# A change to a kernel

A Trainium2 kernel in Tile for eight cores. Each change is traced through the code before it is run; then its result is given, and at the end why.

## The inputs

From the reference program:

~~~python
kernel_name = 'mk_adaln_d1_jaxref_r8_e1b811'
~~~

The reference program's inputs, by name, type and shape, before any split over the cores:

~~~text
L0_attn_embeddings: bfloat16 [16, 256, 128]
L0_attn_guidance_trajectories: bfloat16 [64, 128]
L0_ffn_wqkv: bfloat16 [2, 128, 1536]
L0_ffn_q_scale: bfloat16 [2, 64]
L0_ffn_k_scale: bfloat16 [2, 64]
L0_ffn_wo: bfloat16 [2, 512, 128]
L0_ffn_ln_g: bfloat16 [2, 128]
L0_ffn_ln_b: bfloat16 [2, 128]
L0_ffn_w1: bfloat16 [2, 128, 682]
L0_ffn_b1: bfloat16 [2, 682]
L0_ffn_w2: bfloat16 [2, 341, 128]
L0_ffn_b2: bfloat16 [2, 128]
L0_c: bfloat16 [16, 128]
L0_wmod: bfloat16 [128, 768]
~~~

## The kernel

This version passes the check below. Parts that the changes do not touch are left out, as marked.

~~~python
import numpy as np
import ml_dtypes
import concourse.bass as bass
import concourse.tile as tile
from concourse import mybir
FP = mybir.dt.float32
BF = mybir.dt.bfloat16
HF = mybir.dt.float16
ACT = mybir.ActivationFunctionType
ALU = mybir.AluOpType
AX = mybir.AxisListType
B = 2
S = 256
D = 128
H = 8
HID = 341
CH = [(0, 114), (114, 114), (228, 113)]
NEG = -1.0e30
MESH = ("core_a", "core_b", "hbm")
def input_shard_spec():
    return {
        "L0_attn_embeddings": (MESH, None, None),
        "L0_c": (MESH, None),
    }
def _consts():
    cols = {}
    parts = []
    off = 0
    def add(name, a):
        nonlocal off
        a = np.asarray(a, np.float32)
        full = np.zeros((128, a.shape[1]), np.float32)
        full[: a.shape[0]] = a
        cols[name] = (off, a.shape[1])
        parts.append(full)
        off += a.shape[1]
# ... lines 37 to 56 left out
    early = off
    add("blk", r[:, None] // 32 == r[None, :] // 32)
    for q in range(4):
        s_ = np.zeros((128, 128))
        s_[r % 32 == q] = 1
        add("selm%d" % q, s_)
    def ok(i, j):
        return (i >= j) & (i <= j + 64)
# ... lines 65 to 79 left out
    for nm, f in (("tq", np.sqrt(8.0) * sc), ("tk", np.sqrt(8.0) / sc)):
        add(nm, np.tile(np.concatenate([-s_ * f, c * f, s_ * f], 1), (4, 1)))
    add("cen", np.eye(128) - 1.0 / 128)
    add("avg", np.full((128, 128), 1.0 / 128))
    return np.concatenate(parts, 1).astype(np.float16), masks, cols, early, e0
class PB:
    def __init__(self, name, dt=FP):
        self.name, self.dt, self.t, self.left = name, dt, None, 0
LAT = {"PE": 0.2, "DVE": 0.13, "ACT": 0.14, "POOL": 0.16}
class Plan:
    def __init__(self):
        self.ops = []
        self.need = []
        self.avail = {}
    def __call__(self, eng, cost, fn, r=(), w=(), need=0):
        self.ops.append((eng, cost, fn, list(r), list(w)))
        self.need.append(need)
    def solve(self, nbank=8):
        ops = self.ops
        n = len(ops)
        preds = [dict() for _ in range(n)]
        writers, readers = {}, {}
        banks = [[] for _ in range(n)]
        uses = {}
        base = [0.0] * n
        def dep(i, j):
            if i != j:
                a, b = ops[j][0], ops[i][0]
                lat = 0.0 if a == b == "PE" else LAT[a]
                if a != "PE" and b == "PE":
                    lat -= 0.08
                preds[i][j] = max(lat, 0.0)
        for i, (eng, cost, fn, r, w) in enumerate(ops):
            for k in r:
                if k in self.avail:
                    base[i] = max(base[i], self.avail[k])
                for j in writers.get(k, ()):
                    dep(i, j)
                readers.setdefault(k, []).append(i)
            for k in w:
                if isinstance(k, PB):
                    if k not in writers:
                        banks[i].append(k)
                    for j in writers.get(k, ()):
                        dep(i, j)
                rd = readers.pop(k, [])
                for j in rd:
                    dep(i, j)
                if [j for j in rd if j != i]:
                    writers[k] = []
                writers.setdefault(k, []).append(i)
            for k in set(x for x in r + w if isinstance(x, PB)):
                uses[k] = uses.get(k, 0) + 1
        succ = [[] for _ in range(n)]
        for i in range(n):
            for j, l in preds[i].items():
                succ[j].append((i, l))
        prio = [0.0] * n
        for i in range(n - 1, -1, -1):
            prio[i] = ops[i][1] + max([l + prio[k] for k, l in succ[i]], default=0.0)
        left = dict(uses)
        free = [0.0] * nbank
        efree = {"PE": 0.0, "DVE": 0.0, "ACT": 0.0, "POOL": 0.0}
        npred = [len(p) for p in preds]
        rt = list(base)
        ready = {e: [i for i in range(n) if npred[i] == 0 and ops[i][0] == e] for e in efree}
        out = []
        fin = [0.0] * n
        while len(out) < n:
            best = None
            for e, lst in ready.items():
                cand = []
                for i in lst:
                    st = max(rt[i], efree[e])
                    nb = len(banks[i])
                    if nb:
                        nb = max(nb, self.need[i])
                        if len(free) < nb:
                            continue
                        st = max(st, sorted(free)[nb - 1])
                    cand.append((st, i))
                if not cand:
                    continue
                m = min(cand)[0]
                st, i = min(((st, i) for st, i in cand if st <= m + 0.02), key=lambda x: -prio[x[1]])
                if best is None or (st, -prio[i]) < (best[0], -prio[best[1]]):
                    best = (st, i)
            assert best is not None, "no bank order"
            st, i = best
            eng, cost, fn, r, w = ops[i]
            ready[eng].remove(i)
            free.sort()
            del free[: len(banks[i])]
            f = st + cost
            efree[eng] = f
            fin[i] = f
            out.append((st, i))
            for k in set(x for x in r + w if isinstance(x, PB)):
                left[k] -= 1
                if left[k] == 0:
                    free.append(f + 0.15)
            for k, l in succ[i]:
                rt[k] = max(rt[k], f + l)
                npred[k] -= 1
                if npred[k] == 0:
                    ready[ops[k][0]].append(k)
        self.makespan = max(fin)
        self.order = [i for st, i in sorted(out)]
        self.start = dict((i, st) for st, i in out)
        return self.order
def P_(cols):
    return cols / 1200.0
def V_(cols, rate=1.04, ptr=0):
    return 0.065 + cols * rate / 1000.0 + 0.06 * ptr
def A_(cols, psum=True, ptr=0):
    return (0.05 if psum else 0.093) + cols * 0.000833 + 0.093 * ptr
def kernel(tc: tile.TileContext, ins: dict, outs: list) -> None:
    nc = tc.nc
    pe, dve, act, pool = nc.tensor, nc.vector, nc.scalar, nc.gpsimd
    blob, masks, cols, early, e0 = _consts()
    table = nc.inline_tensor(blob, name="const_blob")
# ... lines 201 to 207 left out
    ):
        def SB(name, shape, dt):
            return wp.tile(list(shape), dt, name=name)
# ... lines 211 to 214 left out
        G = SB("G", [64, D], BF)
# ... lines 216 to 224 left out
        def C(name):
            o, n = cols[name]
            return cst[:, o : o + n]
        nrow = 64 + 64 + 128 + 128 + 128 + 682
        rows = SB("rows", [1, 2, nrow], BF)
        o = 0
        ro = {}
        for nm, n in (("q_scale", 64), ("k_scale", 64), ("ln_g", 128), ("ln_b", 128), ("b2", 128), ("b1", 682)):
# ... lines 233 to 235 left out
        wqkv, wqk, wo, w1, w2 = [], [], [], [], []
# ... lines 237 to 260 left out
        def const(name, v, dt=FP, shape=(128, 1)):
            t = SB(name, shape, dt)
            dve.memset(t[:], v)
            return t
        onescol = const("onescol", 1.0, BF)
        ones = const("ones", 1.0, HF, (128, 128))
        eps = const("eps", 1e-5)
        tiny = const("tiny", 6e-20)
        ln256 = const("ln256", float(np.log(256.0)))
        one = const("one", 1.0, BF, (1, 1))
        xT = SB("xT", [128, 2, S], FP)
# ... lines 272 to 281 left out
        O = Plan()
        O.avail = {
            "x": 2.4, "c": 2.8, "wmod": 4.0, "cst0": 4.3, "G": 4.5, "cst1": 4.8, "rows": 8.5, "wqkv0": 6.0, "cst2": 8.2,
            "identb": 8.4, "msk": 8.9, "wo0": 9.6, "w10": 10.0, "w20": 10.6, "wqkv1": 12.0, "wo1": 12.5, "w11": 13.0, "w21": 13.5,
        }
        cpool = [0]
        def T(nm, shape=(128, 2), dt=FP):
            cpool[0] += 1
            return SB("%s_%d" % (nm, cpool[0]), shape, dt)
        def mm(out, l_, r_, start=True, stop=True, **kw):
            pe.matmul(out, l_, r_, start=start, stop=stop, **kw)
        th, den, om = T("th"), T("den"), T("om")
        scs = [T("sc", dt=BF) for _ in range(3)]
        O("ACT", A_(2, False), lambda: act.activation(th[:], cT[:], ACT.Exp, scale=-1.0), ["c"], ["th"])
        O("DVE", V_(2), lambda: dve.tensor_scalar(den[:], th[:], 1.0, None, ALU.add), ["th"], ["den"])
        O("DVE", V_(16), lambda: dve.reciprocal(den[:], den[:]), ["den"], ["den2"])
        O("DVE", V_(2), lambda: dve.tensor_mul(om[:], den[:], cT[:]), ["den2"], ["om0"])
        for q in range(3):
            O("DVE", V_(2), lambda q=q: dve.tensor_copy(scs[q][:], om[:]), ["om%d" % q], ["sc%d" % q])
            if q < 2:
                O("DVE", V_(2), lambda q=q: dve.tensor_sub(om[:], om[:], scs[q][:]), ["sc%d" % q], ["om%d" % (q + 1)])
        p_c = PB("p_c")
        for q in range(3):
            def f(q=q):
                for s in range(6):
                    mm(p_c.t[:, 2 * s : 2 * s + 2], wmod[:, s, :], scs[q][:], q == 0 and s == 0, q == 2, skip_group_check=True)
# ... lines 308 to 310 left out
        O("DVE", V_(12), lambda: dve.tensor_scalar(mod1[:], pcv(), 1.0, None, ALU.add), [p_c], ["mod1"])
        O("DVE", V_(12), lambda: dve.tensor_copy(modT[:], pcv()), [p_c], ["modT"])
        sgn, cgT, ca06 = T("sgn", (128, 2, 2)), T("cgT", (128, 2, 2)), T("ca06")
        O("DVE", V_(4), lambda: dve.tensor_scalar(sgn[:], modT[:, 2:6:3, :], 0.0, None, ALU.is_ge), ["modT"], ["sg0"])
        O("DVE", V_(4), lambda: dve.tensor_scalar(sgn[:], sgn[:], 2.0, -1.0, ALU.mult, ALU.add), ["sg0"], ["sg1"])
        O("DVE", V_(4), lambda: dve.tensor_mul(cgT[:], sgn[:], modT[:, 2:6:3, :]), ["sg1"], ["cg0"])
        O(
            "DVE", V_(4), lambda: dve.scalar_tensor_tensor(cgT[:], cgT[:], 0.25, sgn[:], ALU.max, ALU.mult), ["cg0"], ["cgT"],
        )
        O("DVE", V_(2), lambda: dve.tensor_scalar(ca06[:], mod1[:, 1, :], 0.6, None, ALU.mult), ["mod1"], ["ca06"])
        cg = T("cg", (128, 2, 2, D), HF)
        dgb = T("dgb", (128, 2, D), HF)
        for b in range(2):
# ... lines 324 to 328 left out
                    "DVE", V_(128, 0.26, 1), lambda dg=dg, src=src: dve.tensor_scalar(dg[:], ident, src, None, ALU.mult),
# ... lines 330 to 335 left out
            O(
                "ACT", A_(256), lambda p_m=p_m, b=b: act.copy(
                    cg[:, b, :, :], p_m.t[:, :256].rearrange("p (i d) -> p i d", i=2)
                ), [p_m], [("cg", b)],
# ... lines 340 to 343 left out
        O("DVE", V_(1), lambda: dve.tensor_scalar(gss[:], gss[:], 1e-16, None, ALU.max), ["gss"], ["gss2"])
        O("ACT", A_(1, False), lambda: act.activation(gl[:], gss[:], ACT.Ln), ["gss2"], ["gl"])
        O("ACT", A_(1, False), lambda: act.activation(grs[:], gl[:], ACT.Exp, scale=-0.5), ["gl"], ["grs"])
        O("DVE", V_(128, 0.26, 1), lambda: dve.tensor_scalar(gn[:], G[:], grs[:], None, ALU.mult), ["grs"], ["gn"])
        p_g = PB("p_g", HF)
        O("PE", P_(64), lambda: pe.transpose(p_g.t[:, :64], gn[:], ident[0:64, 0:64]), ["gn", "cst0"], [p_g])
        O("ACT", A_(64), lambda: act.copy(gnT[:], p_g.t[:, :64]), [p_g], ["gnT"])
        O("POOL", 0.5, lambda: pool.tensor_scalar(G4[:, :D], G[:], 0.4, None, ALU.mult), ["G"], ["G4"])
        for l in range(2):
            for j in range(2):
                for g in range(2):
                    O(
                        "POOL", 0.34, lambda l=l, j=j, g=g: pool.tensor_copy(
                            wqk[l][:, j, g, :, :, :], wqkv[l][:, j, 4 * g : 4 * g + 4, :, :].rearrange("k h r e -> k r h e")
                        ), ["wqkv%d" % l], [("wqk", l, j)],
                    )
        p_v = PB("p_v")
        colT = T("colT", (128, 2, 8))
        rep = T("rep", (1, 2, 4, 4, 32), BF)
        b1c = T("b1c", (114, 2, 6))
        for l in range(2):
            for j, nm in ((0, "q_scale"), (2, "k_scale")):
                for hf in range(2):
                    rr = rows[:, l, ro[nm] + 32 * hf : ro[nm] + 32 * hf + 32]
                    O(
                        "POOL", 0.23, lambda l=l, j=j, hf=hf, rr=rr: pool.tensor_copy(
                            rep[:, l, j + hf, :, :], rr[:, None, :].broadcast_to([1, 4, 32])
                        ), ["rows"], ["rep"],
                    )
        def f():
            first = True
            for l in range(2):
                for j in range(4):
                    mm(p_v.t[:, l * 8 + j : l * 8 + j + 1], rep[:, l, j, :, :], one[:], first, True, skip_group_check=True)
                    first = False
                for j, nm in ((4, "ln_g"), (5, "ln_b"), (6, "b2")):
                    mm(
                        p_v.t[:, l * 8 + j : l * 8 + j + 1], rows[:, l, ro[nm] : ro[nm] + 128], one[:], False, True,
                        skip_group_check=True,
                    )
                for hf in range(2):
                    for c, (c0, cn) in enumerate(CH):
                        f0 = ro["b1"] + hf * HID + c0
                        oo = 16 + l * 6 + hf * 3 + c
                        mm(p_v.t[:cn, oo : oo + 1], rows[:, l, f0 : f0 + cn], one[:], False, True, skip_group_check=True)
        O("PE", 1.7, f, ["rep", "rows"], [p_v])
        def f():
            act.copy(colT[:, :, 0:7], p_v.t[:, :16].rearrange("p (l c) -> p l c", l=2)[:, :, 0:7])
            pb = p_v.t[:, 16:28].rearrange("p (l h c) -> p l h c", l=2, h=2)
            bv = b1c.rearrange("p l (h c) -> p l h c", h=2)
            act.copy(bv[:, :, :, 0:2], pb[:114, :, :, 0:2])
            act.copy(bv[:113, :, :, 2:3], pb[:113, :, :, 2:3])
        O("ACT", 0.2, f, [p_v], ["colT"])
        tabs = [T("tab", (128, 2, 2, 512), HF) for l in range(2)]
        for l in range(2):
            for j, nm in ((1, "tk"), (0, "tq")):
                for hf in range(2):
                    src = C(nm)[:, 256:768] if hf == 0 else C(nm)[:, 0:512]
                    O(
                        "DVE", V_(512, 0.26, 1), lambda l=l, j=j, hf=hf, src=src: dve.tensor_scalar(
                            tabs[l][:, j, hf, :], src, colT[:, l, 2 * j + hf : 2 * j + hf + 1], None, ALU.mult
                        ), ["cst2", "colT"], [("tab", l, j, hf)],
                    )
        xn = T("xn", (128, 2, 2, D), HF)
# ... lines 408 to 411 left out
        hn = T("hn", (128, 2, 2, D), HF)
        def layernorm(src, dst, b, tg, keys, bcols):
            st_, mv, t, rs = T("bst", (128, 2, 6)), T("bmv", (128, 2, 2)), T("brl"), T("brs")
            for i in range(2):
                O("DVE", 0.2, lambda i=i: dve.bn_stats(st_[:, i, :], src[:, b, i, :]), keys(i), [(tg, "st", b, i)])
                O("DVE", 0.07, lambda i=i: dve.bn_aggr(mv[:, i, :], st_[:, i, :]), [(tg, "st", b, i)], [(tg, "mv", b)])
            O("ACT", 0.19, lambda: act.activation(t[:], mv[:, :, 1], ACT.Ln, bias=eps[:, 0:1]), [(tg, "mv", b)], [(tg, "l", b)])
            O("ACT", 0.1, lambda: act.activation(rs[:], t[:], ACT.Exp, scale=-0.5), [(tg, "l", b)], [(tg, "rs", b)])
            for i in range(2):
                O(
                    "DVE", bcols, lambda i=i: dve.tensor_scalar(
                        dst[:, b, i, :], src[:, b, i, :], mv[:, i, 0:1], rs[:, i : i + 1], ALU.subtract, ALU.mult
                    ), [(tg, "rs", b), (tg, "mv", b)], [(tg, "n", b, i)],
                )
        def front(b):
            layernorm(x, xn, b, "x", lambda i: ["x"], 0.22)
            xk = [("x", "n", b, 0), ("x", "n", b, 1)]
            p_d, p_dm, p_t = PB("p_d"), PB("p_dm"), PB("p_t")
            d = [C("d0"), C("d1")]
            def f():
                for i in range(2):
                    mm(p_d.t[:, :256], xn[:, b, i, :], d[i], i == 0, i == 1)
            O("PE", P_(512), f, xk + ["cst0"], [p_d])
            sqd, difT = T("sqd", (128, S), BF), T("difT", (128, S), HF)
            m1 = mod1[:, 1, b : b + 1]
            O("ACT", A_(256, True, 1), lambda: act.activation(sqd[:], p_d.t[:, :256], ACT.Square, scale=m1), [p_d, "mod1"], [("sqd", b)])
            O("DVE", V_(256, 1.04, 1), lambda: dve.tensor_scalar(difT[:], p_d.t[:, :256], m1, None, ALU.mult), [p_d, "mod1"], [("difT", b)])
            def f():
                for t in range(2):
                    ts = slice(t * 128, t * 128 + 128)
                    mm(p_dm.t[:, 128 + t : 129 + t], sqd[:, ts], onescol[:])
            O("PE", 0.06, f, [("sqd", b)], [p_dm])
            def f():
                for t in range(2):
                    ts = slice(t * 128, t * 128 + 128)
                    mm(p_dm.t[:, t * 64 : t * 64 + 64], difT[:, ts], gnT[:])
            O("PE", 0.11, f, [("difT", b), "gnT"], [p_dm])
            def f():
                for t in range(2):
                    for i in range(2):
                        mm(p_t.t[:, t * 128 : t * 128 + 128], d[i][:, t * 128 : t * 128 + 128], xn[:, b, i, :], i == 0, i == 1)
# ... lines 453 to 456 left out
            K = lambda *n: [(k, b) for k in n]
            O("DVE", V_(2), lambda: dve.tensor_scalar(msafe[:], mag2(), 1e-18, None, ALU.max), [p_dm], K("msafe"))
            O("DVE", V_(2), lambda: dve.tensor_scalar(val[:], mag2(), 1e-12, None, ALU.is_gt), [p_dm], K("val"))
# ... lines 460 to 464 left out
                "DVE", V_(128), lambda: dve.tensor_reduce(
                    dm[:], p_dm.t[:, :128].rearrange("p (k g) -> p k g", k=2), AX.X, ALU.max, negate=True
                ), [p_dm], K("dm"),
            )
            O("DVE", V_(2), lambda: dve.scalar_tensor_tensor(inv2[:], inv[:], 2.0, val[:], ALU.mult, ALU.mult), K("inv", "val"), K("inv2"))
            O("DVE", V_(2), lambda: dve.tensor_mul(nb[:], dm[:], inv2[:]), K("dm", "inv2"), K("nb"))
# ... lines 471 to 477 left out
            O("DVE", V_(2), lambda: dve.tensor_scalar(t1[:], ex[:], 1.0, None, ALU.add), K("ex"), K("t1"))
            O("DVE", V_(16), lambda: dve.reciprocal(t1[:], t1[:]), K("t1"), K("t2"))
            O("DVE", V_(2), lambda: dve.tensor_scalar(mw[:], t1[:], 2.0, -1.0, ALU.mult, ALU.add), K("t2"), K("mw"))
            O("DVE", V_(2), lambda: dve.scalar_tensor_tensor(alpha[:], mw[:], 0.5, inv2[:], ALU.mult, ALU.mult), K("mw", "inv2"), K("alpha"))
            O("POOL", 0.12, lambda: pool.tensor_copy(z[:, b, :, D : D + 1], mw[:, :, None]), K("mw"), K("z"))
            for t in range(2):
                O(
                    "DVE", V_(128, 1.04, 1), lambda t=t: dve.scalar_tensor_tensor(
                        z[:, b, t, :D], p_t.t[:, t * 128 : t * 128 + 128], alpha[:, t : t + 1], cg[:, b, 0, :], ALU.mult, ALU.mult
                    ), [p_t] + K("alpha", "cg"), K("z"),
# ... lines 488 to 491 left out
                    "DVE", 0.2, lambda t=t: dve.tensor_scalar(
                        eb[:, b, t, :], e[:, b, t, :], esum[:, t : t + 1], mw[:, t : t + 1], ALU.mult, ALU.mult
                    ), K("es", "mw"), K("eb"),
# ... lines 495 to 497 left out
            def f():
                for i in range(2):
                    mm(p_u.t[:64, 0:256], eb[:, b, i, :], w[i], i == 0, i == 1)
            O("PE", P_(512), f, K("eb") + ["cst1"], [p_u])
            U = T("U", (64, 256), HF)
            O("ACT", A_(256), lambda: act.copy(U[:], p_u.t[:64, 0:256]), [p_u], K("U"))
            pv_ = lambda: p_o.t[:, :258].rearrange("p (t d) -> p t d", t=2)
            def f():
                for t in range(2):
                    for i in range(2):
                        mm(pv_()[:, t, :], w[i][:, t * 128 : t * 128 + 128], z[:, b, i, :], t == 0 and i == 0, False, skip_group_check=True)
            O("PE", P_(516), f, K("z") + ["cst1"], [p_o], need=2)
            def f():
                for t in range(2):
                    mm(pv_()[:, t, :], U[:, t * 128 : t * 128 + 128], G4[:], False, True, skip_group_check=True)
            O("PE", P_(258), f, K("U") + ["G4"], [p_o])
            ws, tr = T("ws"), T("tr", (128, 2, D))
            O("DVE", V_(2), lambda: dve.tensor_scalar(ws[:], pv_()[:, :, D], 1e-8, None, ALU.max), [p_o], K("ws"))
# ... lines 516 to 518 left out
                    "DVE", V_(128, 1.04, 1), lambda t=t: dve.scalar_tensor_tensor(
                        tr[:, t, :], pv_()[:, t, :D], ws[:, t : t + 1], cg[:, b, 1, :], ALU.mult, ALU.mult
                    ), [p_o] + K("ws2", "cg"), [("tr", b, t)],
                )
                O("DVE", V_(128), lambda t=t: dve.tensor_add(x1[:, b, t, :], tr[:, t, :], x[:, b, t, :]), [("tr", b, t)], [("x1", b, t)])
# ... lines 524 to 529 left out
            O(
                "DVE", V_(256, 1.04, 2), lambda: dve.tensor_scalar(
                    xsh[0][:64, b, :].rearrange("p (t i) -> p i t", i=2), ph(slice(0, 64)), sc_[:64, :], bi[:64, :], ALU.mult, ALU.add
                ), [p_h], [("xs", 0, b)],
            )
            def f():
                pp_ = ph(slice(64, 128))
                act.activation(
                    xsh[0][64:128, b, 1:256:2], pp_[:, 0, :], ACT.Identity, scale=sc_[64:128, :], bias=bi[64:128, :]
                )
                act.activation(
                    xsh[0][64:128, b, 2:256:2], pp_[:, 1, :127], ACT.Identity, scale=sc_[64:128, :], bias=bi[64:128, :]
                )
            O("ACT", 0.68, f, [p_h], [("xs", 0, b)])
            O(
                "DVE", V_(256, 1.04, 2), lambda: dve.tensor_scalar(
                    xT[:, b, :].rearrange("p (t i) -> p i t", i=2), ph(slice(0, 128)), sc_, bi, ALU.mult, ALU.add
                ), [p_h], [("xT", b)],
            )
        idr = msk[:, 0:128].rearrange("p (a q) -> p a q", a=2)
        mr = msk[:, 128:640].rearrange("p (a t k) -> p a t k", a=2, t=2)
        rot_ = [T("rot", (128, 2, 2, 512), HF) for b in range(2)]
        sq_ = [[T("sq", (128, 2, 512), BF) for j in range(2)] for b in range(2)]
        lss_ = [[T("lss", (128, 512)) for j in range(2)] for b in range(2)]
        rb_ = [[T("rb", (128, 512)) for j in range(2)] for b in range(2)]
        X_ = [[T("X", (128, 2, 512), HF) for j in range(2)] for b in range(2)]
        mAB = [[[T("mAB", (128, 2, 2, 256), HF) for h in range(2)] for j in range(2)] for b in range(2)]
        P__ = [T("P", (128, 4, 512), HF) for b in range(2)]
        on_ = [T("on", (128, 2, H, 64), HF) for b in range(2)]
        oT_ = [T("oT", (128, 4, 256), HF) for b in range(2)]
        mT_ = [T("mT", (128, 128), BF) for b in range(2)]
        def attention(l, b):
            xk = ("xs", 2 * l, b)
            xs = xsh[2 * l][:, b, :]
            rot, P, on, oT, mT = rot_[b], P__[b], on_[b], oT_[b], mT_[b]
            setL = ["setL%d" % l]
            for j in (1, 0):
                sq, lss, rb, X = sq_[b][j], lss_[b][j], rb_[b][j], X_[b][j]
                px = [PB("p_qk") for _ in range(2)]
                for hf in range(2):
                    def f(hf=hf, j=j, px=px):
                        for g in range(2):
                            mm(px[hf].t[:, g * 256 : g * 256 + 256], wqk[l][:, j, g, hf, :, :], xs)
                    O("PE", P_(512), f, [xk, ("wqk", l, j)], [px[hf]], need=3 - hf)
                    O("ACT", A_(512), lambda hf=hf, sq=sq, px=px: act.activation(sq[:, hf, :], px[hf].t[:], ACT.Square), [px[hf]], [("sq", b, j, hf)])
                p_r = PB("p_r")
                for hf in range(2):
                    O(
                        "PE", P_(512), lambda hf=hf, sq=sq, p_r=p_r: mm(p_r.t[:], C("blk"), sq[:, hf, :], hf == 0, hf == 1),
                        [("sq", b, j, hf), "cst2"], [p_r],
                    )
                O(
                    "ACT", A_(512, True, 1), lambda lss=lss, p_r=p_r: act.activation(lss[:], p_r.t[:], ACT.Ln, scale=65536.0, bias=tiny[:, 0:1]),
                    [p_r] + setL, [("lss", b, j)],
                )
                O(
                    "ACT", A_(512, False, 1), lambda lss=lss, rb=rb: act.activation(rb[:], lss[:], ACT.Exp, scale=-0.5, bias=ln256[:, 0:1]),
                    [("lss", b, j)], [("rb", b, j)],
                )
                for hf in range(2):
                    O(
                        "DVE", V_(512), lambda hf=hf, X=X, rb=rb, px=px: dve.scalar_tensor_tensor(
                            X[:, hf, :], rb[:], 1e12, px[hf].t[:], ALU.min, ALU.mult
                        ), [px[hf], ("rb", b, j)], [("X", b, j, hf)],
                    )
                    def f(hf=hf, X=X, j=j):
                        xin = X[:, hf, :].rearrange("p (g t) -> p g t", g=2)
                        tb = tabs[l][:, j, hf, :].rearrange("p (r t) -> p r t", r=2)
                        dve.tensor_tensor(
                            mAB[b][j][hf][:], xin[:, None, :, :].broadcast_to([128, 2, 2, 256]),
                            tb[:, :, None, :].broadcast_to([128, 2, 2, 256]), ALU.mult,
                        )
                    O("DVE", V_(1024, 0.52), f, [("X", b, j, hf), ("tab", l, j, hf)], [("mAB", b, j)])
                O(
                    "DVE", V_(1024, 0.52), lambda j=j: dve.tensor_add(
                        rot[:, j, :, :], mAB[b][j][0].rearrange("p r g t -> p r (g t)"), mAB[b][j][1].rearrange("p r g t -> p r (g t)")
                    ), [("mAB", b, j)], [("rot", b, j)],
                )
            for i, t0 in enumerate((0, 64, 128)):
                p = PB("p_v2")
                O("PE", P_(512), lambda p=p, t0=t0: mm(p.t[:], xs[:, t0 : t0 + 128], wqkv[l][:, 2, :, :, :]), [xk, "wqkv%d" % l], [p])
                O(
                    "ACT", A_(512), lambda p=p, i=i: act.copy(vaug[b][i][:, :, 0:64], p.t.rearrange("p (h d) -> p h d", h=H)),
                    [p], [("vaug", b, i)],
                )
            def rv(j, hh, r, g, t0, n):
                return rot[32 * hh : 32 * hh + 32, j, r, g * 256 + t0 : g * 256 + t0 + n]
            pss = [PB("p_s%d" % hh) for hh in range(4)]
            def f():
                for ab in range(2):
                    for par in range(2):
                        for hh in range(4):
                            hs = slice(32 * hh, 32 * hh + 32)
                            if par == 0:
                                rhs = mr[hs, ab, None, :, :].broadcast_to([32, 2, 2, 128])
                            else:
                                rhs = mr[hs, ab, 1, None, :].broadcast_to([32, 4, 128])
                            mm(
                                pss[hh].t[64 * par : 64 * par + 64, :], idr[hs, ab, :], rhs, ab == 0, False,
                                tile_position=(32 * hh, 64 * par), skip_group_check=True,
                            )
            O("PE", P_(1024) + 0.11, f, [("X", b, 0, 1), ("X", b, 1, 1), "msk"], pss)
            def f():
                for g in range(2):
                    for p_ in range(2):
                        for r in range(2):
                            for par in range(2):
                                for hh in range(4):
                                    k0 = 0 if p_ == 0 else 64 + 64 * par
                                    mm(
                                        pss[hh].t[64 * par : 64 * par + 64, g * 256 + p_ * 128 : g * 256 + p_ * 128 + 128],
                                        rv(0, hh, r, g, 128 * p_ + 64 * par, 64), rv(1, hh, r, g, k0, 128),
                                        False, r == 1, tile_position=(32 * hh, 64 * par), skip_group_check=True,
                                    )
# ... lines 644 to 646 left out
                    "DVE", V_(512), lambda hh=hh: dve.tensor_reduce(
                        mt_in[b][:, 32 * hh : 32 * hh + 4], pss[hh].t.rearrange("p (k n) -> p k n", k=4), AX.X, ALU.max, negate=True
                    ), [pss[hh]], [("mt", b)],
                )
            p_mt = PB("p_mt", BF)
            O("PE", P_(128), lambda: pe.transpose(p_mt.t[:, :128], mt_in[b][:], identb[:]), [("mt", b), "identb"], [p_mt, ("pmt", b)])
            O("DVE", V_(128, 0.52), lambda: dve.tensor_copy(mT[:], p_mt.t[:, :128]), [p_mt], [("mT", b)])
            pst = [PB("p_st%d" % hh) for hh in range(4)]
            def f():
                for ab in range(2):
                    for typ in (1, 0):
                        for hh in range(4):
                            hs = slice(32 * hh, 32 * hh + 32)
                            ov = pst[hh].t.rearrange("p (g w q) -> p g w q", g=2, w=4)
                            w0, nw = (1, 3) if typ else (0, 1)
                            mm(
                                ov[:, :, w0 : w0 + nw, :], mr[hs, ab, typ, :],
                                idr[hs, ab, None, None, :].broadcast_to([32, 2, nw, 64]),
                                ab == 0 and typ == 1, False, tile_position=(32 * hh, 0), skip_group_check=True,
                            )
                for g in range(2):
                    for q0, n, k0 in ((0, 128, 0), (128, 64, 64), (192, 64, 128)):
                        for r in range(2):
                            for hh in range(4):
                                mm(
                                    pst[hh].t[:, g * 256 + q0 : g * 256 + q0 + n], rv(1, hh, r, g, k0, 128), rv(0, hh, r, g, q0, n),
                                    False, False, tile_position=(32 * hh, 0), skip_group_check=True,
                                )
            O("PE", P_(2048) + 0.11, f, [("rot", b, 0), ("rot", b, 1), ("pmt", b)], pst)
            def f():
                for g in range(2):
                    for p_ in range(2):
                        for hh in range(4):
                            hs = slice(32 * hh, 32 * hh + 32)
                            mm(
                                pst[hh].t[:, g * 256 + p_ * 128 : g * 256 + p_ * 128 + 128],
                                C("selm%d" % (2 * g + p_))[hs, :], mT[hs, :],
                                False, True, tile_position=(32 * hh, 0), skip_group_check=True,
                            )
            O("PE", P_(512) + 0.11, f, [("mT", b)], pst)
            for hh in range(4):
                O("ACT", A_(512), lambda hh=hh: act.activation(P[:, hh, :], pst[hh].t[:], ACT.Exp), [pst[hh]], [("P", b)])
            vk = [("vaug", b, i) for i in range(3)]
            for p_ in range(2):
                for g in range(2):
                    p_o = PB("p_o2")
                    def f(p_=p_, g=g, p_o=p_o):
                        for hh in range(4):
                            for par in range(2):
                                ki = 0 if p_ == 0 else 1 + par
                                q0 = g * 256 + 128 * p_ + 64 * par
                                mm(
                                    p_o.t[64 * par : 64 * par + 64, hh * 65 : hh * 65 + 65],
                                    P[:, hh, q0 : q0 + 64], vaug[b][ki][:, 4 * g + hh, :], tile_position=(0, 64 * par),
                                )
# ... lines 702 to 705 left out
                    O(
                        "DVE", V_(256), lambda pv=pv, rd=rd, p_=p_, g=g: dve.tensor_tensor(
                            on[:, p_, 4 * g : 4 * g + 4, :], pv()[:, :, :64], rd[:, :, None].broadcast_to([128, 4, 64]), ALU.mult
                        ), [p_o, ("rd", b, p_, g)], [("on", b, p_, g)],
                    )
            for p_ in range(2):
                p_t = PB("p_ot", HF)
                for g in range(2):
                    def f(p_=p_, p_t=p_t, g=g):
                        for c in range(2 * g, 2 * g + 2):
                            pe.transpose(p_t.t[:, c * 128 : c * 128 + 128], on[:, p_, 2 * c : 2 * c + 2, :], ident)
                    O("PE", P_(256), f, [("on", b, p_, g)], [p_t])
                O(
                    "ACT", A_(512), lambda p_=p_, p_t=p_t: act.copy(
                        oT[:, :, 128 * p_ : 128 * p_ + 128], p_t.t[:, :512].rearrange("p (c t) -> p c t", c=4)
                    ), [p_t], [("oT", b, p_)],
                )
            p_y = PB("p_y")
            for p_ in range(2):
                def f(p_=p_):
                    for c in range(4):
                        ts = slice(128 * p_, 128 * p_ + 128)
                        mm(p_y.t[:, ts], wo[l][:, c, :], oT[:, c, ts], c == 0, c == 3)
                O("PE", P_(512), f, [("oT", b, p_), "wo%d" % l], [p_y])
            dst = xsh[2 * l + 1]
            kd = ("xs", 2 * l + 1, b)
            O("DVE", V_(256), lambda: dve.tensor_add(dst[:64, b, :], xT[:64, b, :], p_y.t[:64, :256]), [p_y, ("xT", b)], [kd])
            O(
                "DVE", V_(256), lambda: dve.tensor_add(dst[64:128, b, 1:], xT[64:128, b, :255], p_y.t[64:128, :255]),
                [p_y, ("xT", b)], [kd],
            )
            O("DVE", V_(256), lambda: dve.tensor_add(xT[:, b, :], xT[:, b, :], p_y.t[:, :256]), [p_y, ("xT", b)], [("xT", b)])
        csq_ = [T("csq", (128, 256), BF) for b in range(2)]
        lnv_ = [T("lnv", (128, 256)) for b in range(2)]
        rst_ = [T("rst", (128, 256)) for b in range(2)]
        h_ = [T("h", (128, 256), HF) for b in range(2)]
        hid_ = [T("hid", (114, 3, 256), HF) for b in range(2)]
        ga_ = [[T("ga", (114, 256), HF) for c in range(3)] for b in range(2)]
        xo_ = [T("xo", (128, 256), HF) for b in range(2)]
        mine = [SB("mine%d" % b, [128, 2 * D], BF) for b in range(2)]
        def ffn_a(l, b):
            xs = xsh[2 * l + 1][:, b, :]
            p_c, p_var = PB("p_cen"), PB("p_var")
            K = lambda *n: [(k, b) for k in n]
            csq, lnv, rst, h = csq_[b], lnv_[b], rst_[b], h_[b]
            O("PE", P_(256), lambda: mm(p_c.t[:, :256], C("cen"), xs), [("xs", 2 * l + 1, b), "cst2"], [p_c], need=2)
            O("ACT", A_(256), lambda: act.activation(csq[:], p_c.t[:, :256], ACT.Square), [p_c], K("csq"))
            O("PE", P_(256), lambda: mm(p_var.t[:, :256], C("avg"), csq[:]), K("csq"), [p_var])
            O("ACT", A_(256, True, 1), lambda: act.activation(lnv[:], p_var.t[:, :256], ACT.Ln, bias=eps[:, 0:1]), [p_var], K("lnv"))
            O("ACT", A_(256, False), lambda: act.activation(rst[:], lnv[:], ACT.Exp, scale=-0.5), K("lnv"), K("rst"))
            O("DVE", V_(256), lambda: dve.tensor_mul(h[:], p_c.t[:, :256], rst[:]), [p_c] + K("rst"), K("h0"))
            O(
                "DVE", V_(256, 0.26, 2), lambda: dve.tensor_scalar(h[:], h[:], colT[:, l, 4:5], colT[:, l, 5:6], ALU.mult, ALU.add),
                K("h0") + ["colT"], K("h"),
            )
        def ffn_b(l, b):
            h, hid = h_[b], hid_[b]
            K = lambda *n: [(k, b) for k in n]
            for c, (c0, cn) in enumerate(CH):
                p_g = PB("p_gg")
                ga = ga_[b][c]
                def f(p_g=p_g, c0=c0, cn=cn):
                    mm(p_g.t[:cn, :256], w1[l][:, HID + c0 : HID + c0 + cn], h[:])
                    mm(p_g.t[:cn, 256:], w1[l][:, c0 : c0 + cn], h[:])
                O("PE", P_(512), f, K("h") + ["w1%d" % l], [p_g])
                O(
                    "ACT", A_(256, True, 1), lambda p_g=p_g, ga=ga, c=c, cn=cn: act.activation(
                        ga[:cn, :], p_g.t[:cn, :256], ACT.Gelu, bias=b1c[:cn, l, 3 + c : 4 + c]
                    ), [p_g, "setG%d" % l], [("ga", b, c), ("gelu", l)],
                )
                O(
                    "DVE", V_(256, 1.04, 1), lambda p_g=p_g, ga=ga, c=c, cn=cn: dve.scalar_tensor_tensor(
                        hid[:cn, c, :], p_g.t[:cn, 256:], b1c[:cn, l, c : c + 1], ga[:cn, :], ALU.add, ALU.mult
                    ), [p_g, ("ga", b, c)], [("hid", b, c)],
                )
            p_y = PB("p_y2")
            for c, (c0, cn) in enumerate(CH):
                O(
                    "PE", P_(256), lambda c=c, cn=cn: mm(p_y.t[:, :256], w2[l][:cn, c, :], hid[:cn, c, :], c == 0, c == 2),
                    [("hid", b, c), "w2%d" % l], [p_y],
                )
            if l == 0:
                dst = xsh[2]
                kd = ("xs", 2, b)
                O(
                    "DVE", V_(256, 1.04, 1), lambda: dve.scalar_tensor_tensor(
                        dst[:64, b, :], p_y.t[:64, :256], colT[:64, l, 6:7], xT[:64, b, :], ALU.add, ALU.add
                    ), [p_y, ("xT", b)], [kd],
                )
                O(
                    "DVE", V_(256, 1.04, 1), lambda: dve.scalar_tensor_tensor(
                        dst[64:128, b, 1:], p_y.t[64:128, :255], colT[64:128, l, 6:7], xT[64:128, b, :255], ALU.add, ALU.add
                    ), [p_y, ("xT", b)], [kd],
                )
                O(
                    "DVE", V_(256, 1.04, 1), lambda: dve.scalar_tensor_tensor(
                        xT[:, b, :], p_y.t[:, :256], colT[:, l, 6:7], xT[:, b, :], ALU.add, ALU.add
                    ), [p_y, ("xT", b)], [("xT", b)],
                )
                return
            xo = xo_[b]
            O(
                "DVE", V_(256, 1.04, 1), lambda: dve.scalar_tensor_tensor(
                    xo[:], p_y.t[:, :256], colT[:, l, 6:7], xT[:, b, :], ALU.add, ALU.add
                ), [p_y, ("xT", b)], K("xo"),
            )
            p_z = PB("p_z")
            O("DVE", V_(128, 0.26, 1), lambda: dve.tensor_scalar(dgb[:, b, :], ident, cgT[:, 1, b : b + 1], None, ALU.mult), ["cgT"], K("dgb"))
            def f():
                for i in range(2):
                    mm(p_z.t[:, 128 * i : 128 * i + 128], xo[:, i:256:2], dgb[:, b, :])
            O("PE", P_(256), f, K("xo", "dgb"), [p_z])
            O(
                "DVE", V_(256), lambda: dve.tensor_add(
                    mine[b][:], p_z.t[:, :256], x1[:, b, :, :].rearrange("p i d -> p (i d)")
                ), [p_z], K("mine"),
            )
        for b in range(2):
            front(b)
        for l in range(2):
            for b in range(2):
                attention(l, b)
                ffn_a(l, b)
            O(
                "ACT", 1.28, lambda: act.preload_act_table_set("gelu_and_others"),
                [("rst", 0), ("rst", 1)], ["setG%d" % l],
            )
            for b in range(2):
                ffn_b(l, b)
            if l == 0:
                O("ACT", 1.28, lambda: act.preload_act_table_set("natural_log_exp_and_others"), [("gelu", 0)], ["setL1"])
        order = O.solve()
        print("PLAN", O.makespan)
        ET = mybir.EngineType
        with tc.manual_schedule(engines={ET.PE, ET.DVE, ET.Activation, ET.Pool}):
            for i in order:
                eng, cost, fn, r, w = O.ops[i]
                for k in w:
                    if isinstance(k, PB) and k.t is None:
                        k.t = pp.tile([128, 512 if k.dt == FP else 1024], k.dt, tag="s", name=k.name, bufs=8)
                fn()
        every = SB("every", [128, 2, 8, 2 * D], BF)
        with tc.collective(replica_groups=[list(range(8))], shared_outs=[every[:]], sems=2) as cc:
            for b in range(2):
# ... lines 850 to 856 left out
~~~

## The check

Each version is built for the chip and then run in the instruction-level simulator with its race detector on. The run must end, and the outputs must be finite and agree with the reference within bounds. A version can fail by a data race, a semaphore race, a deadlock, NaN or inf, wrong values, a read of memory that it has not written, or a refusal by the build. The simulator fills memory that was never written with NaN and refuses most reads of bytes that still belong to an earlier tile. Tile gives a tile its slot at its first write; tiles of one tag take their slots in the order in which the code first writes them, while other ready work may be reordered; a deadlock over slots is found when the kernel is built. The race detector takes semaphore waits and drains, with what follows from them, as order. Queue order serves between TensorE's matmuls and transposes, except in the row-tile case below; on another engine it does not order a compute instruction's write after an earlier compute instruction's read, whatever the distance. It also counts as data races, when nothing orders them, two engines on one PSUM bank and 32-partition quadrant, reads included; two matmuls from different row tiles of one tiling mode into one bank and quadrant; and two Pool instructions in which different Q7 cores both read or both write the same 16 partitions, the cores being counted from each operand's start partition. A wait on an engine's compute instruction covers its earlier compute instructions. Most reads of SBUF or PSUM bytes last written under another tensor's name are refused, padding included.

## Change 1, to the kernel above

~~~diff
--- before.py
+++ after.py
@@ -90,11 +90,17 @@
     def __init__(self):
         self.ops = []
         self.need = []
+        self.aset = []
+        self.tag = []
+        self.cur = None
         self.avail = {}
-    def __call__(self, eng, cost, fn, r=(), w=(), need=0):
+    def __call__(self, eng, cost, fn, r=(), w=(), need=0, aset=None):
         self.ops.append((eng, cost, fn, list(r), list(w)))
         self.need.append(need)
-    def solve(self, nbank=8):
+        self.aset.append(aset)
+        self.tag.append(self.cur)
+    def solve(self, nbank=8, bias=None):
+        bias = bias or {}
         ops = self.ops
         n = len(ops)
         preds = [dict() for _ in range(n)]
@@ -137,6 +143,8 @@
         prio = [0.0] * n
         for i in range(n - 1, -1, -1):
             prio[i] = ops[i][1] + max([l + prio[k] for k, l in succ[i]], default=0.0)
+        prio = [p + bias.get(t, 0.0) for p, t in zip(prio, self.tag)]
+        cur_set = "L"
         left = dict(uses)
         free = [0.0] * nbank
         efree = {"PE": 0.0, "DVE": 0.0, "ACT": 0.0, "POOL": 0.0}
@@ -157,6 +165,8 @@
                         if len(free) < nb:
                             continue
                         st = max(st, sorted(free)[nb - 1])
+                    if e == "ACT" and self.aset[i] not in (None, cur_set):
+                        st += 1.28
                     cand.append((st, i))
                 if not cand:
                     continue
@@ -168,6 +178,8 @@
             st, i = best
             eng, cost, fn, r, w = ops[i]
             ready[eng].remove(i)
+            if eng == "ACT" and self.aset[i]:
+                cur_set = self.aset[i]
             free.sort()
             del free[: len(banks[i])]
             f = st + cost
@@ -370,13 +382,20 @@
                             rep[:, l, j + hf, :, :], rr[:, None, :].broadcast_to([1, 4, 32])
                         ), ["rows"], ["rep"],
                     )
+        lbc = T("lbc", (128, 2), BF)
+        p_l = PB("p_l")
+        def f():
+            for l in range(2):
+                mm(p_l.t[:, l : l + 1], rows[:, l, ro["ln_b"] : ro["ln_b"] + 128], one[:], l == 0, True, skip_group_check=True)
+        O("PE", 0.15, f, ["rows"], [p_l])
+        O("ACT", A_(2), lambda: act.copy(lbc[:], p_l.t[:, 0:2]), [p_l], ["lbc"])
         def f():
             first = True
             for l in range(2):
                 for j in range(4):
                     mm(p_v.t[:, l * 8 + j : l * 8 + j + 1], rep[:, l, j, :, :], one[:], first, True, skip_group_check=True)
                     first = False
-                for j, nm in ((4, "ln_g"), (5, "ln_b"), (6, "b2")):
+                for j, nm in ((4, "ln_g"), (5, "b2")):
                     mm(
                         p_v.t[:, l * 8 + j : l * 8 + j + 1], rows[:, l, ro[nm] : ro[nm] + 128], one[:], False, True,
                         skip_group_check=True,
@@ -385,15 +404,23 @@
                     for c, (c0, cn) in enumerate(CH):
                         f0 = ro["b1"] + hf * HID + c0
                         oo = 16 + l * 6 + hf * 3 + c
-                        mm(p_v.t[:cn, oo : oo + 1], rows[:, l, f0 : f0 + cn], one[:], False, True, skip_group_check=True)
-        O("PE", 1.7, f, ["rep", "rows"], [p_v])
+                        c1 = hf * HID + c0
+                        mm(p_v.t[:cn, oo : oo + 1], rows[:, l, f0 : f0 + cn], one[:], False, False, skip_group_check=True)
+                        mm(p_v.t[:cn, oo : oo + 1], w1[l][:, c1 : c1 + cn], lbc[:, l : l + 1], False, True, skip_group_check=True)
+        O("PE", 2.5, f, ["rep", "rows", "lbc", "w10", "w11"], [p_v])
         def f():
-            act.copy(colT[:, :, 0:7], p_v.t[:, :16].rearrange("p (l c) -> p l c", l=2)[:, :, 0:7])
+            act.copy(colT[:, :, 0:6], p_v.t[:, :16].rearrange("p (l c) -> p l c", l=2)[:, :, 0:6])
             pb = p_v.t[:, 16:28].rearrange("p (l h c) -> p l h c", l=2, h=2)
             bv = b1c.rearrange("p l (h c) -> p l h c", h=2)
             act.copy(bv[:, :, :, 0:2], pb[:114, :, :, 0:2])
             act.copy(bv[:113, :, :, 2:3], pb[:113, :, :, 2:3])
         O("ACT", 0.2, f, [p_v], ["colT"])
+        w1s = [T("w1s", (128, 2 * HID), HF) for l in range(2)]
+        for l in range(2):
+            O(
+                "POOL", 1.9, lambda l=l: pool.tensor_scalar(w1s[l][:], w1[l][:], colT[:, l, 4:5], None, ALU.mult),
+                ["colT", "w1%d" % l], ["w1s%d" % l],
+            )
         tabs = [T("tab", (128, 2, 2, 512), HF) for l in range(2)]
         for l in range(2):
             for j, nm in ((1, "tk"), (0, "tq")):
@@ -562,7 +589,6 @@
             xk = ("xs", 2 * l, b)
             xs = xsh[2 * l][:, b, :]
             rot, P, on, oT, mT = rot_[b], P__[b], on_[b], oT_[b], mT_[b]
-            setL = ["setL%d" % l]
             for j in (1, 0):
                 sq, lss, rb, X = sq_[b][j], lss_[b][j], rb_[b][j], X_[b][j]
                 px = [PB("p_qk") for _ in range(2)]
@@ -580,11 +606,11 @@
                     )
                 O(
                     "ACT", A_(512, True, 1), lambda lss=lss, p_r=p_r: act.activation(lss[:], p_r.t[:], ACT.Ln, scale=65536.0, bias=tiny[:, 0:1]),
-                    [p_r] + setL, [("lss", b, j)],
+                    [p_r], [("lss", b, j)], aset="L",
                 )
                 O(
                     "ACT", A_(512, False, 1), lambda lss=lss, rb=rb: act.activation(rb[:], lss[:], ACT.Exp, scale=-0.5, bias=ln256[:, 0:1]),
-                    [("lss", b, j)], [("rb", b, j)],
+                    [("lss", b, j)], [("rb", b, j)], aset="L",
                 )
                 for hf in range(2):
                     O(
@@ -601,7 +627,7 @@
                         )
                     O("DVE", V_(1024, 0.52), f, [("X", b, j, hf), ("tab", l, j, hf)], [("mAB", b, j)])
                 O(
-                    "DVE", V_(1024, 0.52), lambda j=j: dve.tensor_add(
+                    "POOL", 1.8, lambda j=j: pool.tensor_add(
                         rot[:, j, :, :], mAB[b][j][0].rearrange("p r g t -> p r (g t)"), mAB[b][j][1].rearrange("p r g t -> p r (g t)")
                     ), [("mAB", b, j)], [("rot", b, j)],
                 )
@@ -685,7 +711,7 @@
                             )
             O("PE", P_(512) + 0.11, f, [("mT", b)], pst)
             for hh in range(4):
-                O("ACT", A_(512), lambda hh=hh: act.activation(P[:, hh, :], pst[hh].t[:], ACT.Exp), [pst[hh]], [("P", b)])
+                O("ACT", A_(512), lambda hh=hh: act.activation(P[:, hh, :], pst[hh].t[:], ACT.Exp), [pst[hh]], [("P", b)], aset="L")
             vk = [("vaug", b, i) for i in range(3)]
             for p_ in range(2):
                 for g in range(2):
@@ -751,13 +777,9 @@
             O("PE", P_(256), lambda: mm(p_c.t[:, :256], C("cen"), xs), [("xs", 2 * l + 1, b), "cst2"], [p_c], need=2)
             O("ACT", A_(256), lambda: act.activation(csq[:], p_c.t[:, :256], ACT.Square), [p_c], K("csq"))
             O("PE", P_(256), lambda: mm(p_var.t[:, :256], C("avg"), csq[:]), K("csq"), [p_var])
-            O("ACT", A_(256, True, 1), lambda: act.activation(lnv[:], p_var.t[:, :256], ACT.Ln, bias=eps[:, 0:1]), [p_var], K("lnv"))
-            O("ACT", A_(256, False), lambda: act.activation(rst[:], lnv[:], ACT.Exp, scale=-0.5), K("lnv"), K("rst"))
-            O("DVE", V_(256), lambda: dve.tensor_mul(h[:], p_c.t[:, :256], rst[:]), [p_c] + K("rst"), K("h0"))
-            O(
-                "DVE", V_(256, 0.26, 2), lambda: dve.tensor_scalar(h[:], h[:], colT[:, l, 4:5], colT[:, l, 5:6], ALU.mult, ALU.add),
-                K("h0") + ["colT"], K("h"),
-            )
+            O("ACT", A_(256, True, 1), lambda: act.activation(lnv[:], p_var.t[:, :256], ACT.Ln, bias=eps[:, 0:1]), [p_var], K("lnv"), aset="L")
+            O("ACT", A_(256, False), lambda: act.activation(rst[:], lnv[:], ACT.Exp, scale=-0.5), K("lnv"), K("rst"), aset="L")
+            O("DVE", V_(256), lambda: dve.tensor_mul(h[:], p_c.t[:, :256], rst[:]), [p_c] + K("rst"), K("h"))
         def ffn_b(l, b):
             h, hid = h_[b], hid_[b]
             K = lambda *n: [(k, b) for k in n]
@@ -765,13 +787,13 @@
                 p_g = PB("p_gg")
                 ga = ga_[b][c]
                 def f(p_g=p_g, c0=c0, cn=cn):
-                    mm(p_g.t[:cn, :256], w1[l][:, HID + c0 : HID + c0 + cn], h[:])
-                    mm(p_g.t[:cn, 256:], w1[l][:, c0 : c0 + cn], h[:])
-                O("PE", P_(512), f, K("h") + ["w1%d" % l], [p_g])
+                    mm(p_g.t[:cn, :256], w1s[l][:, HID + c0 : HID + c0 + cn], h[:])
+                    mm(p_g.t[:cn, 256:], w1s[l][:, c0 : c0 + cn], h[:])
+                O("PE", P_(512), f, K("h") + ["w1s%d" % l], [p_g])
                 O(
                     "ACT", A_(256, True, 1), lambda p_g=p_g, ga=ga, c=c, cn=cn: act.activation(
                         ga[:cn, :], p_g.t[:cn, :256], ACT.Gelu, bias=b1c[:cn, l, 3 + c : 4 + c]
-                    ), [p_g, "setG%d" % l], [("ga", b, c), ("gelu", l)],
+                    ), [p_g], [("ga", b, c)], aset="G",
                 )
                 O(
                     "DVE", V_(256, 1.04, 1), lambda p_g=p_g, ga=ga, c=c, cn=cn: dve.scalar_tensor_tensor(
@@ -789,24 +811,24 @@
                 kd = ("xs", 2, b)
                 O(
                     "DVE", V_(256, 1.04, 1), lambda: dve.scalar_tensor_tensor(
-                        dst[:64, b, :], p_y.t[:64, :256], colT[:64, l, 6:7], xT[:64, b, :], ALU.add, ALU.add
+                        dst[:64, b, :], p_y.t[:64, :256], colT[:64, l, 5:6], xT[:64, b, :], ALU.add, ALU.add
                     ), [p_y, ("xT", b)], [kd],
                 )
                 O(
                     "DVE", V_(256, 1.04, 1), lambda: dve.scalar_tensor_tensor(
-                        dst[64:128, b, 1:], p_y.t[64:128, :255], colT[64:128, l, 6:7], xT[64:128, b, :255], ALU.add, ALU.add
+                        dst[64:128, b, 1:], p_y.t[64:128, :255], colT[64:128, l, 5:6], xT[64:128, b, :255], ALU.add, ALU.add
                     ), [p_y, ("xT", b)], [kd],
                 )
                 O(
                     "DVE", V_(256, 1.04, 1), lambda: dve.scalar_tensor_tensor(
-                        xT[:, b, :], p_y.t[:, :256], colT[:, l, 6:7], xT[:, b, :], ALU.add, ALU.add
+                        xT[:, b, :], p_y.t[:, :256], colT[:, l, 5:6], xT[:, b, :], ALU.add, ALU.add
                     ), [p_y, ("xT", b)], [("xT", b)],
                 )
                 return
             xo = xo_[b]
             O(
                 "DVE", V_(256, 1.04, 1), lambda: dve.scalar_tensor_tensor(
-                    xo[:], p_y.t[:, :256], colT[:, l, 6:7], xT[:, b, :], ALU.add, ALU.add
+                    xo[:], p_y.t[:, :256], colT[:, l, 5:6], xT[:, b, :], ALU.add, ALU.add
                 ), [p_y, ("xT", b)], K("xo"),
             )
             p_z = PB("p_z")
@@ -821,19 +843,14 @@
                 ), [p_z], K("mine"),
             )
         for b in range(2):
+            O.cur = (b, 0)
             front(b)
         for l in range(2):
             for b in range(2):
+                O.cur = (b, l + 1)
                 attention(l, b)
                 ffn_a(l, b)
-            O(
-                "ACT", 1.28, lambda: act.preload_act_table_set("gelu_and_others"),
-                [("rst", 0), ("rst", 1)], ["setG%d" % l],
-            )
-            for b in range(2):
                 ffn_b(l, b)
-            if l == 0:
-                O("ACT", 1.28, lambda: act.preload_act_table_set("natural_log_exp_and_others"), [("gelu", 0)], ["setL1"])
         order = O.solve()
         print("PLAN", O.makespan)
         ET = mybir.EngineType
~~~

### Trace

1. The diff in order.
- `Plan.__init__`, `__call__`, `solve`: new lists `aset`, `tag`, a field `cur`, a `bias` argument; priorities gain `bias.get(t, 0.0)`; an ACT candidate of another table set gets `st += 1.28`.
- `lbc` [128,2] BF and the PSUM tile `p_l`: two K=1 matmuls, one ACT copy.
- `p_v`: column 5 becomes b2; each b1 column gets a second matmul from `w1` and `lbc`; the op now reads "lbc", "w10", "w11".
- `colT` copy narrows to 0:6; `w1s[l]` [128,682] HF is written by Pool.
- attention: `setL` gone, `aset="L"` tags added, the `rot` add moves from DVE to Pool.
- `ffn_a`: the affine on `h` is removed. `ffn_b`: `w1s` replaces `w1`, `setG` gone, `aset="G"`, column 6 becomes 5.
- Main loop: `O.cur`; both preloads removed; `ffn_b` follows `ffn_a` per b.

2. Scheduler code. `O.solve()` passes no bias, so `bias or {}` gives an empty dict and every added term is 0.0. `cur_set = "L"` is set before the loop and updated only when an ACT op with a set is chosen. The penalty touches only ACT candidates, and no ACT op opens a PB: each printed PB is first written by a PE op. PE starts follow `efree["PE"]`, so bank grants stay in start order, and a bank returns at `f + 0.15`, later than its last user's start. Sorting by start therefore keeps each last use of a bank ahead of its regrant. Closed for consistency.

3. Does the longer `p_v` wait jam the banks? `avail["w11"]` is 13.5 by position ("w11" is 13.0, "w21" 13.5, so 13.0 holds). `p_v` cannot start before 13.0. `pss` takes four banks after the X ops and waits on `rot`, hence on `tab`, `colT` and `p_v`. If both batches' `pss` held all eight banks before `p_v` got one, the plan would stop at "no bank order". For that, two batches must finish the front and the q/k norm chain, then find eight free banks, ahead of `p_v`. The `p_v` op needs a single bank, and its priority carries tabs, the Pool work and both layers. The front is a long serial chain after constants at 4.3 and 4.8, with X several microseconds later. A jam here is unlikely, though the exact times sit partly in left-out lines.

4. Other bank cycles with ffn now interleaved. `p_cen` uses `need=2` so `p_var` has a place. `p_gg` is freed by `hid`, which needs no further bank. `p_y2` holds one bank while later `p_gg` tiles want one; `p_ot` and `p_y` hold similarly. `pst` reads `("pmt", b)`, so `p_mt` is already placed when four banks go. A standstill would need eight holders all waiting, such as several px pairs plus these. `need=3 - hf` takes px[0] only with three free and px[1] only with two, leaving one after it. The op that takes that last bank may be `p_v2`, which frees itself. A small risk remains and no printed line proves one.

5. `p_l`. First trip l=0: output [128,1], start True, clearing the bank in all four quadrants; l=1 start False finds its column's bit clear and overwrites, as the Trainium skill's PSUM page states. The ACT copy reads exactly columns 0:2, both written. `lbc` is whole before `p_v` reads it, through key "lbc" and Tile's semaphores. The `f` redefined afterwards does not disturb the function object already stored.

6. `p_v` accumulation. The first matmul (l=0, j=0) writes 128 partitions with start True, clearing everything in the bank. Column `oo` = 16 (l=0, hf=0, c=0): the K=1 matmul finds clear bits and overwrites with b1; the K=128 matmul finds set bits and adds. Middle: oo = 16+6+0+1 = 23. Last: oo = 16+6+3+2 = 27, cn = 113, weight columns 341+228 = 569 to 682, inside 682. Both matmuls of a pair share cn, so rounding to quadrants changes nothing. PE matmuls complete in program order, so b1 lands first.

7. Is K=1 then K=128 into one bank a row-tile race? The stated race is between different row tiles of one tiling mode. Here one covers a row strip from partition 0 and the other the whole array; they overlap in rows and are not two tiles of one mode. Front's `p_o` mixes contractions of 128 (`z`) and 64 (`U`, `G4`) the same way in one bank. Not a race by the rule.

8. Column renumbering. Written per l: 0–3, 4 (ln_g), 5 (b2). The copy takes c 0:6 of each 8, so columns 6 and 7 are never read from PSUM. Readers: tabs use 0–3, `w1s` uses 4:5, and all four residual adds use 5:6. No printed reader of 6 remains.

9. Algebra. Formerly `w1.T @ (n*g + b) + b1`. Now `(g*w1).T @ n + (w1.T @ b + b1)`, with `colT[:, l, 4:5]` scaling along the contraction partitions. Both halves get the bias, since `c1 = hf * HID + c0` matches `f0`, and `b1c` 0:3 and 3:6 are read by value and gate as before. `lbc` copies values that were already BF, so it loses nothing; `w1s` adds one fp16 rounding of the weight, small beside a fp16 `h`.

10. Order of `b1c`. Gelu and `hid` do not name "colT", and the removed affine used to carry it. Now the `p_gg` op reads "w1s%d", whose Pool op reads "colT"; the same ACT function wrote `b1c`. The emission order thus holds transitively. Closed.

11. Operand legality. `w1s` is Pool from SBUF to SBUF with a [128,1] fp32 scalar; the `rot` add is Pool on SBUF fp16 tiles, with no PSUM operand. `w1` against BF `lbc`: `w1` already multiplied HF `h`, and `blk` HF with `sq` BF mixes 16-bit types.

12. Pool against Pool. New Pool ops span partitions 0–127 from start 0; `rep`, `wqk`, `G4` and `z` also start at 0, so each core keeps its own sixteen partitions. The WAR on `mAB` between Pool's read and DVE's l=1 write, and on `rot` between PE and Pool, crosses engines and gets Tile's semaphores; the Plan orders them through ("mAB", b, j) and the rot readers.

13. Reuse across layers without the set barriers. `h_[b]`: readers K("h") in `ffn_b` l=0 are popped by the l=1 `tensor_mul`, giving dependencies. `ga`, `hid`, `lnv` and `rst` are keyed with b likewise; `xsh` is indexed by layer. No printed buffer shared between batches relied on `setG` or `setL1`.

14. Missing preloads. The Trainium skill's ScalarE page says a compiler pass puts a load before each activation that needs one. Removing manual preloads costs time, and the formulas are untouched.

15. Space grows by 2×1364 + 4 bytes per partition, small; no sum is needed. The riskiest new access is the add into `p_v[:cn, oo]`, closed by the single start True over 128 partitions and matching cn. What remains is a possible bank standstill in the reordered plan, which nothing printed establishes. The forecast is a pass.

Verdict before the run: it passes the check (chance of passing: 80 in 100).

### Result

The version passed the check.

## Why change 1 passed

A near version read memory that it had not written, or went out of bounds:

~~~text
concourse.bass_interp.WorkerFailure: Worker process crashed during simulation: 1 (exit code 1), 2 (exit code 1), 3 (exit code 1), 4 (exit code 1), 5 (exit code 1), 6 (exit code 1), 7 (exit code 1), 8 (exit code 1)
Worker 1 raised RuntimeError: Attempt to read data for psum tensor p_v_536 (id: 16) accessed memory that's potentially conflicting with
- p_m_468 (line 862, id: 11)
(The other workers' errors are in this exception's `raised`, and on stderr.)
~~~

From that version to this one:

~~~diff
--- before.py
+++ after.py
@@ -396,5 +396,5 @@
                     mm(p_v.t[:, l * 8 + j : l * 8 + j + 1], rep[:, l, j, :, :], one[:], first, True, skip_group_check=True)
                     first = False
-                for j, nm in ((4, "ln_g"), (6, "b2")):
+                for j, nm in ((4, "ln_g"), (5, "b2")):
                     mm(
                         p_v.t[:, l * 8 + j : l * 8 + j + 1], rows[:, l, ro[nm] : ro[nm] + 128], one[:], False, True,
@@ -410,5 +410,5 @@
         O("PE", 2.5, f, ["rep", "rows", "lbc", "w10", "w11"], [p_v])
         def f():
-            act.copy(colT[:, :, 0:7], p_v.t[:, :16].rearrange("p (l c) -> p l c", l=2)[:, :, 0:7])
+            act.copy(colT[:, :, 0:6], p_v.t[:, :16].rearrange("p (l c) -> p l c", l=2)[:, :, 0:6])
             pb = p_v.t[:, 16:28].rearrange("p (l h c) -> p l h c", l=2, h=2)
             bv = b1c.rearrange("p l (h c) -> p l h c", h=2)
@@ -812,15 +812,15 @@
                 O(
                     "DVE", V_(256, 1.04, 1), lambda: dve.scalar_tensor_tensor(
-                        dst[:64, b, :], p_y.t[:64, :256], colT[:64, l, 6:7], xT[:64, b, :], ALU.add, ALU.add
+                        dst[:64, b, :], p_y.t[:64, :256], colT[:64, l, 5:6], xT[:64, b, :], ALU.add, ALU.add
                     ), [p_y, ("xT", b)], [kd],
                 )
                 O(
                     "DVE", V_(256, 1.04, 1), lambda: dve.scalar_tensor_tensor(
-                        dst[64:128, b, 1:], p_y.t[64:128, :255], colT[64:128, l, 6:7], xT[64:128, b, :255], ALU.add, ALU.add
+                        dst[64:128, b, 1:], p_y.t[64:128, :255], colT[64:128, l, 5:6], xT[64:128, b, :255], ALU.add, ALU.add
                     ), [p_y, ("xT", b)], [kd],
                 )
                 O(
                     "DVE", V_(256, 1.04, 1), lambda: dve.scalar_tensor_tensor(
-                        xT[:, b, :], p_y.t[:, :256], colT[:, l, 6:7], xT[:, b, :], ALU.add, ALU.add
+                        xT[:, b, :], p_y.t[:, :256], colT[:, l, 5:6], xT[:, b, :], ALU.add, ALU.add
                     ), [p_y, ("xT", b)], [("xT", b)],
                 )
@@ -829,5 +829,5 @@
             O(
                 "DVE", V_(256, 1.04, 1), lambda: dve.scalar_tensor_tensor(
-                    xo[:], p_y.t[:, :256], colT[:, l, 6:7], xT[:, b, :], ALU.add, ALU.add
+                    xo[:], p_y.t[:, :256], colT[:, l, 5:6], xT[:, b, :], ALU.add, ALU.add
                 ), [p_y, ("xT", b)], K("xo"),
             )
~~~

The likeliest place to break was the ACT copy of `p_v` into `colT`. Once `ln_b` goes through `lbc`, its old column 5 of `p_v` is written only if another vector takes it.

The near version wrote b2 with `(6, "b2")` and still copied `[:, :, 0:7]`. Of each group of eight it wrote 0–4 and 6, so column 5 (columns 5 and 13 of the bank) was read unwritten. All FP PSUM tiles share `tag="s"` with `bufs=8`, so those bytes still belonged to an earlier tile. The message names exactly that: a read of `p_v_536` that "accessed memory that's potentially conflicting with" `p_m_468`. The message does not name the reading instruction, but this copy is the only read of `p_v` that differs between the two versions. The check states the rule: most reads of bytes still held by an earlier tile are refused.

Here `((4, "ln_g"), (5, "b2"))` makes columns 0–5 contiguous, and `act.copy(colT[:, :, 0:6], ...)` reads just those. Every consumer moved along: the four residual adds now read `colT[:, l, 5:6]`. Had one kept `6:7`, it would read a `colT` column that no printed line writes (not run). The bias columns 16–27 are written over `cn` partitions and read over 114, or 113 for the third chunk, which matches `CH`.

On a chip. No chip run of this version is shown, and a pass in the simulator leaves that open.

The trace in hindsight. The forecast was right. Step 8 decided it: it lists the written columns, the 0:6 copy and the four readers at 5:6, which is where the near version failed. Step 15 instead ranked the `p_v` accumulation as the riskiest access; the near run points to the copy.

Step 3 is false in "13.5 by position": `avail` gives "w11" 13.0, as its own parenthesis then says. The other recounted numbers hold: columns 23 and 27, weights 569 to 682, 2×1364 + 4 = 2732 bytes.

The pass settles the doubt of steps 3, 4 and 15: `solve` found a bank order and nothing hung. Step 3 rested partly on a guess about times in left-out lines, and step 4 left a small risk open. For the simulator, it also settles step 7's mixed contraction sizes in one bank.

To carry over. When a change drops one column from a packed PSUM tile, list the columns still written and compare them with the range the evacuating copy reads, then check that each reader of the copied tile uses the new index.
